# A change to a kernel

A Trainium2 kernel in Tile for eight cores. Each change is traced through the code before it is run; then its result is given, and at the end why.

## The inputs

From the reference program:

~~~python
kernel_name = 'mk_xattn_ffn_d1_seqx_r2_861f9f'
~~~

The reference program's inputs, by name, type and shape, before any split over the cores:

~~~text
x: bfloat16 [2, 2048, 512]
ctx_1024: bfloat16 [2, 77, 512]
L0_xattn_Wq: bfloat16 [512, 512]
L0_xattn_bq: bfloat16 [512]
L0_xattn_Wk: bfloat16 [512, 512]
L0_xattn_bk: bfloat16 [512]
L0_xattn_Wv: bfloat16 [512, 512]
L0_xattn_bv: bfloat16 [512]
L0_xattn_Wo: bfloat16 [512, 512]
L0_xattn_bo: bfloat16 [512]
L0_ffn_w_gate: bfloat16 [1408, 512]
L0_ffn_w_up: bfloat16 [1408, 512]
L0_ffn_w_down: bfloat16 [512, 1408]
~~~

## The kernel

This version passes the check below. Lines that stand in the diff are not repeated here, as marked.

~~~python
import numpy as np
import ml_dtypes
import concourse.bass as bass
from concourse import mybir
from concourse.libnrt import get_dma_mask_from_physical, logical_to_physical_core_id
BF = mybir.dt.bfloat16
F32 = mybir.dt.float32
F16 = mybir.dt.float16
U16 = mybir.dt.uint16
A = mybir.AluOpType
AF = mybir.ActivationFunctionType
X = mybir.AxisListType.X
_ALL = ("core_a", "core_b", "hbm")
GROUP = [list(range(8))]
P = 128
NT = 4
D = 512
S = 77
H = 16
# ... lines 20 to 25 stand in the diff
    return {
        "x": ("core_a", ("core_b", "hbm"), None),
        "ctx_1024": ("core_a", None, None),
        "L0_xattn_Wq": blk,
        "L0_xattn_Wk": blk,
        "L0_xattn_Wv": blk,
        "L0_xattn_Wo": blk,
        "L0_ffn_w_gate": rows,
        "L0_ffn_w_up": rows,
        "L0_ffn_w_down": rows,
    }
def kernel(tc, ins, outs):
    nc = tc.nc
    v, act, pe, pool = nc.vector, nc.scalar, nc.tensor, nc.gpsimd
    out = outs[0]
    x = ins["x"]
    cst_np = np.zeros((P, 128 + 4 * S + 32), np.float32)
    cst_np[:, 0:128] = np.eye(P)
    for g in range(4):
        for m in range(4):
            cst_np[32 * g + m, 128 + m * S:128 + (m + 1) * S] = -1.0
        cst_np[32 * g:32 * g + 32, 128 + 4 * S:] = np.eye(32)
    tri = np.where(np.arange(S)[None, :] > np.arange(P)[:, None], -1e30, 0.0)
    mask_np = np.zeros((8, P, 4, S), np.float32)
    for r in (0, 4):
        mask_np[r, :, 0, :] = tri
        for g in range(4):
            for c in range(3):
                mask_np[r, 32 * g:32 * g + 32, 1 + c, :] = tri[32 * c:32 * c + 32]
    cst_d = nc.inline_tensor(cst_np.astype(ml_dtypes.bfloat16), name="cst_c")
    mask_d = nc.inline_tensor(mask_np.reshape(8, P, 4 * S).astype(ml_dtypes.bfloat16), name="mask_c")
# ... lines 57 to 69 stand in the diff
        ident = cst[:, 0:128]
        negsel = cst[:, 128:128 + 4 * S].rearrange("p (m s) -> p m s", m=4)
        id32 = cst[:, 128 + 4 * S:]
        xt = cp.tile([P, NT, D], BF, name="xt")
        wa = cp.tile([P, 4, 256], BF, name="wa")
# ... lines 75 to 81 stand in the diff
        eps = cp.tile([P, 1], F32, name="eps")
# ... lines 83 to 112 stand in the diff
        pool.memset(vaug[:, :, 32:33], 1.0)
# ... lines 114 to 168 stand in the diff
            wall = wall_a[i // 2]
# ... lines 170 to 436 stand in the diff
~~~

## The check

Each version is built for the chip and then run in the instruction-level simulator with its race detector on. The run must end, and the outputs must be finite and agree with the reference within bounds. A version can fail by a data race, a semaphore race, a deadlock, NaN or inf, wrong values, a read of memory that it has not written, or a refusal by the build. The simulator fills memory that was never written with NaN and refuses most reads of bytes that still belong to an earlier tile. Tile gives a tile its slot at its first write; tiles of one tag take their slots in the order in which the code first writes them, while other ready work may be reordered; a deadlock over slots is found when the kernel is built.

## Change 1, to the kernel above

~~~diff
--- before.py
+++ after.py
@@ -20,6 +20,25 @@
 SB = 2.0 ** 14
 RND = 1.5 * 2.0 ** 32
 EPS = 1e-5
+LPOOL = ()
+HPOOL = ()
+ORDER = """
+ta0 ta1 bn0 tac0 bn1 ag0 bn2 sq0 ag1 rc0 bn3 sq1 ct ta2 xl0 ctc ag3 ta3 rc1 ag2 xt0 xl1 sq3 sq2 tac1 rc3 xt1
+rc2 xl3 xc0 xl2 xt3 wr0 xc1 xt2 xc3 K xc2 ex wr1 Q3 xb1 ws0 kc ws1 wi0 Q0 xb2 qc3 wi1 wm0 xb3 W wm1 qc0 wc1 wm2
+xb0 S3 vc Q2 wR0 mx32 wc0 mx30 Q1 qc2 wQ1 mx31 wm3 S0 qc1 wQ0 wR1 mx33 wQ2 S1 mx03 mx01 wt1 mx13 mx00 mt3 wt0
+wtc1 mx10 mx02 mc3 wtc0 mx12 E3 mx11 wQ3 S2 X31 X33 mx23 mt0 mx22 X32 mt1 mx20 X30 wd mx21 mc1 mc0 V30 wdc V31
+nr30 E1 nm30 nr31 nm31 mt2 X12 o3 mc2 X13 E2 oc3 X10 O3 X11 X21 X22 E0 X20 lb3 xr3 la3 X23 lv3 V10 lp3 X03 V11
+nr10 V20 X02 nm10 V21 ln3 nr11 X00 nr20 nm11 X01 nr21 nm20 o1 xn3 nm21 V00 V01 oc1 nr00 o2 La3 si O1 nm00 Lb3
+nr01 Lc3 nm01 oc2 Ld3 o0 Le3 xr1 O2 lb1 oc0 Lf3 la1 lv1 lp1 l3 xr2 lb2 O0 lc3 ln1 la2 lv2 xn1 lp2 G320 La1 xr0
+G300 lb0 sg32 Lb1 G311 ln2 la0 Lc1 sg30 lv0 Ld1 xn2 lp0 G301 Le1 Lf1 G331 ln0 gm30 xn0 La2 l1 G321 lc1 La0 G330
+Lb2 gm32 Lc2 G121 Lb0 sg33 Ld2 Lc0 G111 Le2 Ld0 G101 gm33 Le0 Ha31 G120 G131 Lf0 sg12 Hb31 Lf2 G100 Hc31 gm12
+G110 Hd31 sg10 He31 G130 gm10 sg11 Hf31 l0 sg13 l2 gm11 G310 lc0 gm13 lc2 Ha10 G031 sg31 Ha11 G200 G210 gm31
+sg20 Hb11 Hb10 Ha30 G230 sg21 G221 Hc10 sg23 Hb30 Hc11 G020 Hd10 Hd11 G201 He10 sg02 Hc30 G211 He11 Hd30 G001
+Hf11 gm21 G021 gm20 He30 G220 Ha20 G000 gm02 sg22 Hf30 G231 sg00 Hb20 gm22 h31 Hc20 gm23 h30 hc31 Hd20 G010
+Ha21 hc30 G030 sg01 gm00 D301 He20 sg03 Hb21 Hf10 G011 Hc21 Hf20 h11 gm01 h10 hc11 Hd21 h20 Ha00 D300 hc10 D310
+gm03 hc20 Hb00 He21 D10 Hc00 Ha01 Hf21 D20 Hd00 Hb01 yo30 Hc01 h21 He00 Hd01 D11 hc21 Hf00 He01 Hf01 h00 yo1
+D21 hc00 h01 yo2 D00 hc01 D01 D311 yo0 yo31
+"""
 def input_shard_spec():
     rows = (_ALL, None)
     blk = (("core_b", "hbm"), "core_a")
@@ -57,13 +76,10 @@
     from contextlib import ExitStack
     with ExitStack() as st:
         cp = st.enter_context(tc.sbuf_pool(name="const", bufs=1))
-        wk = st.enter_context(tc.sbuf_pool(name="work", bufs=2))
-        bank = st.enter_context(tc.psum_pool(name="bank", bufs=6))
-        mm = st.enter_context(tc.psum_pool(name="mm", bufs=2))
+        bank = st.enter_context(tc.psum_pool(name="bank", bufs=8))
         def bankt():
             return bank.tile([P, 512], F32, name="bankt")
-        def mmt():
-            return mm.tile([P, 512], F32, name="mmt")
+        mmt = bankt
         def trt():
             return bankt()[:].bitcast(BF)
         cst = cp.tile([P, 128 + 4 * S + 32], BF, name="cst")
@@ -75,7 +91,7 @@
         ctx = cp.tile([S, D], BF, name="ctx")
         bqk = cp.tile([8, 128], BF, name="bqk")
         bvb = cp.tile([S, D], BF, name="bvb")
-        bop = cp.tile([P, D], BF, name="bop")
+        bob = cp.tile([P, D], BF, name="bob")
         mask = cp.tile([P, 4, S], BF, name="mask")
         w = cp.tile([P, 2240], BF, name="w")
         gu = w[:, 0:1536].rearrange("p (g k) -> p g k", g=3)
@@ -83,30 +99,29 @@
         scr = cp.tile([P, 1], F32, name="scr")
         v.memset(eps[:], EPS)
         wg, wu, wd = ins["L0_ffn_w_gate"], ins["L0_ffn_w_up"], ins["L0_ffn_w_down"]
-        act.dma_start(out=cst[:], in_=cst_d[:, :])
-        for i, n in enumerate(("Wq", "Wk", "Wv", "Wo")):
-            nc.sync.dma_start(out=wa[:, i, :], in_=ins["L0_xattn_" + n][:, :])
-        for t in range(0, NT, 2):
-            act.dma_start(out=xt[:, t:t + 2, :], in_=x[0, t * P:(t + 2) * P, :].rearrange("(t p) d -> p t d", p=P))
+        act.dma_start(out=wa[:, 0, :], in_=ins["L0_xattn_Wq"][:, :])
         act.activation(scr[:], eps[:], AF.Sqrt)
+        nc.sync.dma_start(out=cst[:], in_=cst_d[:, :])
+        nc.sync.dma_start(out=wa[:, 1, :], in_=ins["L0_xattn_Wk"][:, :])
+        for t0, t1 in ((0, 1), (1, 2), (2, 4)):
+            nc.sync.dma_start(out=xt[:, t0:t1, :], in_=x[0, t0 * P:t1 * P, :].rearrange("(t p) d -> p t d", p=P))
+        nc.sync.dma_start(out=ctx[:], in_=ins["ctx_1024"][0])
+        for i, b in enumerate(("bq", "bk")):
+            nc.sync.dma_start(out=bqk[4 * i:4 * i + 4, :], in_=ins["L0_xattn_" + b][:].rearrange("(m p) -> m p", m=4))
+        nc.sync.dma_start(out=wa[:, 2, :], in_=ins["L0_xattn_Wv"][:, :])
+        nc.sync.dma_start(out=wa[:, 3, :], in_=ins["L0_xattn_Wo"][:, :])
         pool.memset(w[96:128, 1024:1536], 0.0)
-        pool.memset(bop[:], 0.0)
         nc.sync.dma_start(out=gu[:, 0, :], in_=wg[0:128, :])
         nc.sync.dma_start(out=gu[0:48, 1, :], in_=wg[128:176, :])
         nc.sync.dma_start(out=gu[48:128, 1, :], in_=wu[0:80, :])
         nc.sync.dma_start(out=gu[0:96, 2, :], in_=wu[80:176, :])
-        nc.sync.dma_start(out=ctx[:], in_=ins["ctx_1024"][0])
-        for i, b in enumerate(("bq", "bk")):
-            nc.sync.dma_start(out=bqk[4 * i:4 * i + 4, :], in_=ins["L0_xattn_" + b][:].rearrange("(m p) -> m p", m=4))
+        pid = nc.sync.partition_id()
+        nc.sync.dma_start(out=mask[:].rearrange("p c s -> p (c s)"),
+                          in_=mask_d[bass.ds(pid, 1), :, :].rearrange("o p s -> (o p) s"))
         nc.sync.dma_start(out=w[0:64, 1536:2240], in_=wd[:, 0:704])
         nc.sync.dma_start(out=w[64:128, 1536:2240], in_=wd[:, 704:1408])
         nc.sync.dma_start(out=bvb[:], in_=ins["L0_xattn_bv"][:].unsqueeze(0).broadcast_to([S, D]))
-        nc.sync.dma_start(out=bop[0:1, :], in_=ins["L0_xattn_bo"][:].unsqueeze(0))
-        pid = nc.sync.partition_id()
-        nc.sync.dma_start(out=mask[:].rearrange("p c s -> p (c s)"),
-                          in_=mask_d[bass.ds(pid, 1), :, :].rearrange("o p s -> (o p) s"))
-        ones = cp.tile([P, 128], BF, name="ones")
-        pool.memset(ones[:], 1.0)
+        nc.sync.dma_start(out=bob[:], in_=ins["L0_xattn_bo"][:].unsqueeze(0).broadcast_to([P, D]))
         mhalf = cp.tile([P, 1], F32, name="mhalf")
         pool.memset(mhalf[:], -0.5)
         vaug = cp.tile([S, H, 33], BF, name="vaug")
@@ -114,55 +129,40 @@
         mx = cp.tile([P, NT, 4, 32], BF, name="mx")
         pool.memset(mx[:], 0.0)
         eng = mybir.EngineType
-        slab_a = [cp.tile([P, 512], BF, name=f"slab_a{j}") for j in range(2)]
-        wall_a = [cp.tile([P, 8, 512], BF, name=f"wall_a{j}") for j in range(2)]
-        for j in range(2):
-            ps = trt()
-            for i in range(2):
-                for c in range(2):
-                    k = (i * 2 + c) * 128
-                    pe.transpose(ps[:, k:k + 128], wa[:, 2 * j + i, c * 128:(c + 1) * 128], ident)
-            act.copy(slab_a[j][:], ps[:, 0:512])
+        rot = st.enter_context(tc.sbuf_pool(name="rot", bufs=3))
+        st.enter_context(tc.manual_schedule(engines={eng.PE, eng.Activation, eng.DVE, eng.Pool}))
+        fns = {}
+        T = {}
+        def step(name):
+            def reg(f):
+                fns[name] = f
+                return f
+            return reg
         def gather(pairs):
             with tc.collective(replica_groups=GROUP, shared_outs=[d[:] for d, _ in pairs], sems=len(pairs)) as cc:
                 for (dst, src), recv in zip(pairs, cc.sems):
                     inc = cc.remote_dma_broadcast_einops(dst[:], src[:], remote_sem=recv, repeat="R p n -> S p R n")
                     cc.wait_inc(recv, inc, acquire=[dst[:]])
-        gather(list(zip(wall_a, slab_a)))
-        def ln_stats(src, mv):
-            st6 = wk.tile([P, 6], F32, name="st6")
-            v.bn_stats(st6[:], src)
-            v.bn_aggr(mv, st6[:])
-        xlnT = cp.tile([P, 4, D], BF, name="xlnT")
-        mv1 = cp.tile([P, NT, 2], F32, name="mv1")
-        sd1 = cp.tile([P, NT], F32, name="sd1")
-        rstd1 = cp.tile([P, NT], F32, name="rstd1")
-        xln = cp.tile([P, NT, D], BF, name="xln")
-        for t0 in range(0, NT, 2):
-            t1 = t0 + 2
-            for t in range(t0, t1):
-                ln_stats(xt[:, t, :], mv1[:, t, :])
-            act.activation(sd1[:, t0:t1], mv1[:, t0:t1, 1], AF.Sqrt, bias=eps[:])
-            v.reciprocal(rstd1[:, t0:t1], sd1[:, t0:t1])
-            for t in range(t0, t1):
-                v.tensor_scalar(xln[:, t, :], xt[:, t, :], mv1[:, t, 0:1], rstd1[:, t:t + 1], op0=A.subtract, op1=A.mult)
-        act.activation(scr[:], eps[:], AF.Exp)
-        for t in range(NT):
-            ps = trt()
-            for c in range(4):
-                pe.transpose(ps[:, c * 128:(c + 1) * 128], xln[:, t, c * 128:(c + 1) * 128], ident)
-            act.copy(xlnT[:, :, t * 128:(t + 1) * 128], ps[:, 0:512].rearrange("p (c n) -> p c n", c=4))
-        ctxT = cp.tile([P, 4, S], BF, name="ctxT")
-        bqkT = cp.tile([P, 8], F32, name="bqkT")
-        ps = trt()
-        for c in range(4):
-            pe.transpose(ps[:, c * 128:c * 128 + S], ctx[:, c * 128:(c + 1) * 128], ident[0:S, 0:S])
-        act.copy(ctxT[:], ps[:, 0:512].rearrange("p (c n) -> p c n", c=4)[:, :, 0:S])
-        ps = trt()
-        pe.transpose(ps[:, 0:8], bqk[:], ident[0:8, 0:8])
-        isq = float(1.0 / np.sqrt(32.0))
-        act.mul(bqkT[:, 0:4], ps[:, 0:4], isq)
-        act.copy(bqkT[:, 4:8], ps[:, 4:8])
+        def transposes(name, src, n=4):
+            T[name] = trt()
+            for c in range(n):
+                pe.transpose(T[name][:, c * 128:(c + 1) * 128], src[:, c * 128:(c + 1) * 128], ident)
+        def four(ap):
+            return ap[:, 0:512].rearrange("p (c n) -> p c n", c=4)
+        slab_a = [cp.tile([P, 512], BF, name=f"slab_a{j}") for j in range(2)]
+        wall_a = [cp.tile([P, 8, 512], BF, name=f"wall_a{j}") for j in range(2)]
+        @step("ta")
+        def _(i):
+            if i % 2 == 0:
+                T["ta", i // 2] = trt()
+            for c in range(2):
+                k = (i % 2 * 2 + c) * 128
+                pe.transpose(T["ta", i // 2][:, k:k + 128], wa[:, i, c * 128:(c + 1) * 128], ident)
+        @step("tac")
+        def _(j):
+            act.copy(slab_a[j][:], T["ta", j][:, 0:512])
+            if j:
+                gather(list(zip(wall_a, slab_a)))
         def wslice(i, kc, m=None):
             k = (i % 2 * 2 + kc % 2) * 128
             a = kc // 2 * 4
@@ -170,267 +170,296 @@
             if m is None:
                 return wall[:, a:a + 4, k:k + 128]
             return wall[:, a + m, k:k + 128]
+        xlnT = cp.tile([P, 4, D], BF, name="xlnT")
+        st1 = cp.tile([P, NT, 6], F32, name="st1")
+        mv1 = cp.tile([P, NT, 2], F32, name="mv1")
+        sd1 = cp.tile([P, NT], F32, name="sd1")
+        rstd1 = cp.tile([P, NT], F32, name="rstd1")
+        xln = cp.tile([P, NT, D], BF, name="xln")
+        step("bn")(lambda t: v.bn_stats(st1[:, t, :], xt[:, t, :]))
+        step("ag")(lambda t: v.bn_aggr(mv1[:, t, :], st1[:, t, :]))
+        step("sq")(lambda t: act.activation(sd1[:, t:t + 1], mv1[:, t, 1:2], AF.Sqrt, bias=eps[:]))
+        step("rc")(lambda t: v.reciprocal(rstd1[:, t:t + 1], sd1[:, t:t + 1]))
+        step("xl")(lambda t: v.tensor_scalar(xln[:, t, :], xt[:, t, :], mv1[:, t, 0:1], rstd1[:, t:t + 1], op0=A.subtract, op1=A.mult))
+        step("xt")(lambda t: transposes(("x", t), xln[:, t]))
+        step("xc")(lambda t: act.copy(xlnT[:, :, t * 128:(t + 1) * 128], four(T["x", t])))
+        ctxT = cp.tile([P, 4, S], BF, name="ctxT")
+        bqkT = cp.tile([P, 8], F32, name="bqkT")
+        isq = float(1.0 / np.sqrt(32.0))
+        @step("ct")
+        def _():
+            T["c"] = trt()
+            for c in range(4):
+                pe.transpose(T["c"][:, c * 128:c * 128 + S], ctx[:, c * 128:(c + 1) * 128], ident[0:S, 0:S])
+            pe.transpose(T["c"][:, 512:520], bqk[:], ident[0:8, 0:8])
+        @step("ctc")
+        def _():
+            act.copy(ctxT[:], four(T["c"])[:, :, 0:S])
+            act.copy(bqkT[:], T["c"][:, 512:520])
+        step("ex")(lambda: act.activation(scr[:], eps[:], AF.Exp))
+        step("si")(lambda: act.activation(scr[:], eps[:], AF.Silu))
         kT = cp.tile([P, 4, S], BF, name="kT")
         qT = cp.tile([P, 4, D], BF, name="qT")
-        def k_proj():
-            ps = mmt()
+        @step("K")
+        def _():
+            ps = T["K"] = mmt()
             for m in range(4):
                 for kc in range(4):
                     pe.matmul(ps[:, m * 128:m * 128 + S], wslice(1, kc, m), ctxT[:, kc, :], start=(kc == 0), stop=(kc == 3))
-            v.tensor_tensor(kT[:], ps[:].rearrange("p (m s) -> p m s", m=4)[:, :, 0:S],
-                            bqkT[:, 4:8].unsqueeze(2).broadcast_to([P, 4, S]), A.add)
-        def q_proj(m):
-            ps = mmt()
-            for kc in range(4):
-                pe.matmul(ps[:], wslice(0, kc, m), xlnT[:, kc, :], start=(kc == 0), stop=(kc == 3))
-            act.activation(qT[:, m, :], ps[:], AF.Identity, bias=bqkT[:, m:m + 1], scale=isq)
-        def v_proj():
-            ps = mmt()
+        step("kc")(lambda: v.tensor_tensor(kT[:], T["K"][:].rearrange("p (m s) -> p m s", m=4)[:, :, 0:S],
+                                           bqkT[:, 4:8].unsqueeze(2).broadcast_to([P, 4, S]), A.add))
+        @step("Q")
+        def _(t):
+            ps = T["Q", t] = mmt()
+            for m in range(4):
+                for kc in range(4):
+                    pe.matmul(ps[:, m * 128:(m + 1) * 128], wslice(0, kc, m), xlnT[:, kc, t * 128:(t + 1) * 128], start=(kc == 0), stop=(kc == 3))
+        @step("qc")
+        def _(t):
+            for m in range(4):
+                act.activation(qT[:, m, t * 128:(t + 1) * 128], T["Q", t][:, m * 128:(m + 1) * 128], AF.Identity, bias=bqkT[:, m:m + 1])
+        @step("W")
+        def _():
+            ps = T["W"] = mmt()
             for kc in range(4):
                 pe.matmul(ps[0:S, :], ctxT[:, kc, :], wslice(2, kc), start=(kc == 0), stop=(kc == 3))
-            v.tensor_tensor(vaug[:, :, 0:32], ps[0:S, :].rearrange("p (h d) -> p h d", h=H),
-                            bvb[:].rearrange("p (h d) -> p h d", h=H), A.add)
-        mT = cp.tile([P, D], BF, name="mT")
-        pT = [cp.tile([S, 4, 4, 128], BF, name=f"pT{t}") for t in range(NT)]
-        yout = cp.tile([P, NT, D], BF, name="yout")
-        rbuf = cp.tile([P, NT, 8, D], BF, name="rbuf")
-        x2b = cp.tile([P, NT, D], BF, name="x2b")
-        xqT = cp.tile([P, NT, 4, 128], BF, name="xqT")
-        ao_t, mv_t, h_t = {}, {}, {}
-        def stage_S(t):
-            tok = slice(t * 128, (t + 1) * 128)
-            ps = [bankt() for _ in range(4)]
-            if t == 0:
-                for g in range(4):
-                    pe.matmul(ps[g][:, 0:4 * S], ident, mask[:, 0].unsqueeze(1).broadcast_to([P, 4, S]), start=True, stop=False)
-            for m in range(4):
-                for g in range(4):
-                    r = slice(32 * g, 32 * g + 32)
-                    pe.matmul(ps[g][:, m * S:(m + 1) * S], qT[r, m, tok], kT[r, m, :], start=(t > 0), stop=(t > 0 or m == 3))
-            for g in range(4):
-                v.tensor_reduce(mx[:, t, g, 0:4], ps[g][:, 0:4 * S].rearrange("p (m s) -> p m s", m=4), axis=X, op=A.max)
-        def stage_s(t):
-            tok = slice(t * 128, (t + 1) * 128)
-            pt = trt()
-            pe.transpose(pt[:, 0:128], mx[:, t].rearrange("p g c -> p (g c)"), ident)
-            act.copy(mT[:, tok], pt[:, 0:128])
-        def stage_E(t):
-            tok = slice(t * 128, (t + 1) * 128)
-            rs = [slice(32 * g, 32 * g + 32) for g in range(4)]
-            ps = [bankt() for _ in range(4)]
-            for m in range(4):
-                c0 = m * 128
-                for g in range(4):
-                    pe.matmul(ps[g][0:S, c0:c0 + 128], kT[rs[g], m, :], qT[rs[g], m, tok], start=True, stop=False)
-                for g in range(4):
-                    pe.matmul(ps[g][0:S, c0:c0 + 128], negsel[rs[g], m, :], mT[rs[g], tok], start=False, stop=(t > 0))
-                if t == 0:
-                    for c in range(3):
-                        for g in range(4):
-                            pe.matmul(ps[g][0:S, c0 + 32 * c:c0 + 32 * c + 32], mask[rs[g], 1 + c, :], id32[rs[g], :],
-                                      start=False, stop=(c == 2))
-            for g in range(4):
-                act.activation(pT[t][:, g], ps[g][0:S, :].rearrange("p (m n) -> p m n", m=4), AF.Exp)
-        def stage_V(t):
-            ao = wk.tile([P, D], BF, name="ao")
-            for i in range(2):
-                ps = bankt()
-                for k in range(8):
-                    h = 8 * i + k
-                    pe.matmul(ps[:, k * 33:k * 33 + 33], pT[t][:, h % 4, h // 4, :], vaug[:, h, :], start=True, stop=True)
-                av = ps[:, 0:264].rearrange("p (h e) -> p h e", h=8)
-                rs = wk.tile([P, 8], F32, name="rs")
-                v.reciprocal(rs[:], av[:, :, 32])
-                v.tensor_tensor(ao[:, i * 256:(i + 1) * 256].rearrange("p (h d) -> p h d", h=8), av[:, :, 0:32],
-                                rs[:].unsqueeze(2).broadcast_to([P, 8, 32]), A.mult)
-            ao_t[t] = ao
-        def stage_o(t):
-            ao = ao_t[t]
-            pt = trt()
-            for c in range(4):
-                pe.transpose(pt[:, c * 128:(c + 1) * 128], ao[:, c * 128:(c + 1) * 128], ident)
-            aoT = wk.tile([P, 4, 128], BF, name="aoT")
-            act.copy(aoT[:], pt[:, 0:512].rearrange("p (c n) -> p c n", c=4))
-            ao_t[t] = aoT
-        def stage_O(t):
-            aoT = ao_t[t]
-            ps = mmt()
-            pe.matmul(ps[:], ident, xt[:, t, :], start=True, stop=False)
-            pe.matmul(ps[:], ones[:], bop[:], start=False, stop=False)
-            for kc in range(4):
-                pe.matmul(ps[:], aoT[:, kc, :], wslice(3, kc), start=False, stop=(kc == 3))
-            mv = wk.tile([P, 2], F32, name="mv2")
-            ln_stats(ps[:], mv[:])
-            ve = wk.tile([P, 1], F32, name="ve2")
-            rstd = wk.tile([P, 1], F32, name="rstd2")
-            nmr = wk.tile([P, 1], F32, name="nmr2")
-            v.tensor_scalar(ve[:], mv[:, 1:2], EPS, None, op0=A.add)
-            pool.tensor_tensor(rstd[:], ve[:], mhalf[:], A.pow)
-            v.scalar_tensor_tensor(nmr[:], mv[:, 0:1], -1.0, rstd[:], A.mult, A.mult)
-            xn = wk.tile([P, D], BF, name="xn")
-            act.activation(xn[:].rearrange("p (j b) -> p b j", j=16), ps[:].rearrange("p (b j) -> p b j", j=16),
-                           AF.Identity, bias=nmr[:], scale=rstd[:])
-            act.copy(x2b[:, t, :], ps[:])
-            mv_t[t] = xn
-        def quant(src, nrm, b, tag):
-            n = nrm * 16 * b
-            pj = "p (r j b) -> p r j b"
-            am = wk.tile([P, nrm * b], F32, name="am" + tag)
-            v.tensor_reduce(am[:].rearrange("p (r b) -> p r b", r=nrm),
-                            src.rearrange("p (r j b) -> p r b j", r=nrm, j=16), axis=X, op=A.max, apply_absolute_value=True)
-            sc = wk.tile([P, nrm * b], BF, name="sc" + tag)
-            inv = wk.tile([P, nrm * b], BF, name="inv" + tag)
-            v.tensor_scalar(sc[:], am[:], SB / 6.0, 1e-12 * SB, op0=A.mult, op1=A.max)
-            with nc.allow_low_precision(reason="block scale kept in bf16"):
-                v.reciprocal(inv[:], sc[:])
-            y = wk.tile([P, n], F16, name="y" + tag)
-            bc = lambda z: z[:].rearrange("p (r b) -> p r b", r=nrm).unsqueeze(2).broadcast_to([P, nrm, 16, b])
-            v.tensor_tensor(y[:].rearrange(pj, r=nrm, j=16), src.rearrange(pj, r=nrm, j=16), bc(inv), A.mult)
-            v.tensor_scalar(y[:].bitcast(U16), y[:].bitcast(U16), RND, -RND, op0=A.add, op1=A.add)
-            q = wk.tile([P, n], BF, name="q" + tag)
-            v.tensor_tensor(q[:].rearrange(pj, r=nrm, j=16), y[:].rearrange(pj, r=nrm, j=16), bc(sc), A.mult)
-            return q
-        def stage_L(t):
-            mv_t[t] = quant(mv_t[t][:], 1, 32, "x")
-        def stage_l(t):
-            xq = mv_t[t]
-            pt = trt()
-            for c in range(4):
-                pe.transpose(pt[:, c * 128:(c + 1) * 128], xq[:, c * 128:(c + 1) * 128], ident)
-            act.copy(xqT[:, t], pt[:, 0:512].rearrange("p (c n) -> p c n", c=4))
-        def stage_G(t, rp):
-            if rp == 0:
-                h_t[t] = [wk.tile([P, 704], BF, name=f"h{i}") for i in range(2)]
-            h = h_t[t][rp // 2]
-            pg, pu = bankt(), bankt()
-            for u, ps in enumerate((pg, pu)):
-                for kc in range(4):
-                    pe.matmul(ps[:, 0:352], xqT[:, t, kc, :],
-                              wall_g[:, 2 * rp:2 * rp + 2, kc * 352 + u * 176:kc * 352 + (u + 1) * 176],
-                              start=(kc == 0), stop=(kc == 3))
-            sg = wk.tile([P, 352], BF, name="sg")
-            act.activation(sg[:], pg[:, 0:352], AF.Silu)
-            b0 = (rp % 2) * 22
-            dst = h[:].rearrange("p (j b) -> p j b", j=16)[:, :, b0:b0 + 22].rearrange("p j b -> p b j")
-            v.tensor_tensor(dst, pu[:, 0:352].rearrange("p (b j) -> p b j", j=16),
-                            sg[:].rearrange("p (b j) -> p b j", j=16), A.mult)
-        hq_t, hT_t = {}, {}
-        def stage_H(t, i):
-            hq_t[t, i] = quant(h_t[t][i][:], 1, 44, "h")
-        def stage_h(t, i):
-            if i == 0:
-                hT_t[t] = [wk.tile([P, 5, 128], BF, name="hTa"), wk.tile([P, 6, 128], BF, name="hTb")]
-            hT = hT_t[t][i]
-            q = hq_t[t, i]
-            pt = trt()
-            if i == 0:
-                for c in range(5):
-                    pe.transpose(pt[:, c * 128:(c + 1) * 128], q[:, c * 128:(c + 1) * 128], ident)
-                act.copy(hT[:], pt[:, 0:640].rearrange("p (c n) -> p c n", n=128))
-            else:
-                q0 = hq_t[t, 0]
-                pe.transpose(pt[0:64, 0:128], q0[:, 640:704], ident)
-                pe.transpose(pt[64:128, 0:128], q[:, 0:64], ident)
-                for c in range(5):
-                    pe.transpose(pt[:, (c + 1) * 128:(c + 2) * 128], q[:, 64 + c * 128:64 + (c + 1) * 128], ident)
-                act.copy(hT[:], pt[:, 0:768].rearrange("p (c n) -> p c n", n=128))
-        dps = {}
-        def stage_D(t, i):
-            hT = hT_t[t][i]
-            if i == 0:
-                dps[t] = mmt()
-                pe.matmul(dps[t][:], ident, x2b[:, t, :], start=True, stop=False)
-            ps = dps[t]
-            n = 6 if i else 5
-            for c in range(n):
-                k = (5 * i + c) * 64
-                pe.matmul(ps[:], hT[:, c, :], wall_d[:, :, k:k + 64], start=False, stop=(i == 1 and c == n - 1))
-            if i:
-                act.copy(yout[:, t, :], ps[:])
-                send(t)
-        def send(t):
-            o = out.rearrange("a (r t p) d -> t p (a r) d", r=4, p=P)[t]
-            for arm in tc.SwitchCoreId([mybir.EngineType.Pool, mybir.EngineType.SP], n=128):
-                r = arm.logical % 8
-                base = arm.logical - r
-                tgt = logical_to_physical_core_id(base)
-                if r:
-                    cc.remote_dma(rbuf[:, t, r, :], yout[:, t, :], remote_sem=cc.sems[t], pid=tgt % 8,
-                                  routing_id=arm.pa.rid, dma_engine_mask=get_dma_mask_from_physical(int(arm) % 128, tgt))
-                else:
-                    tot = sum(get_dma_mask_from_physical(logical_to_physical_core_id(base + k), tgt).bit_count() for k in range(1, 8))
-                    cc.wait_entry_barrier(synchronizes=[rbuf[:]])
-                    cc.wait_inc(cc.sems[t], tot, acquire=[rbuf[:, t]])
-                    nc.sync.dma_start(out=o[:, 0], in_=yout[:, t, :])
-                    nc.sync.dma_start(out=o[:, 1:8], in_=rbuf[:, t, 1:8, :])
+        step("vc")(lambda: v.tensor_tensor(vaug[:, :, 0:32], T["W"][0:S, :].rearrange("p (h d) -> p h d", h=H),
+                                           bvb[:].rearrange("p (h d) -> p h d", h=H), A.add))
         nb = 140
         wam = cp.tile([P, nb], F32, name="wam")
         wsc = cp.tile([P, nb], BF, name="wsc")
         wsf = cp.tile([P, nb], F32, name="wsf")
         winv = cp.tile([P, nb], F32, name="winv")
         wy = cp.tile([P, 2240], F16, name="wy")
-        wq = cp.tile([P, 2240], BF, name="wq")
-        def wquant(b0, b1, groups):
-            c0, c1 = b0 * 16, b1 * 16
-            v.tensor_reduce(wam[:, b0:b1], w[:, c0:c1].rearrange("p (b j) -> p b j", j=16), axis=X, op=A.max,
-                            apply_absolute_value=True)
-            v.tensor_scalar(wsf[:, b0:b1], wam[:, b0:b1], SB / 6.0, 1e-12 * SB, op0=A.mult, op1=A.max)
-            v.tensor_copy(wsc[:, b0:b1], wsf[:, b0:b1])
-            v.reciprocal(winv[:, b0:b1], wsf[:, b0:b1])
-            for g0, n in groups:
-                e = slice(g0 * 16, (g0 + n) * 16)
-                v.tensor_tensor(wy[:, e].rearrange("p (j b) -> p b j", j=16), w[:, e].rearrange("p (b j) -> p b j", j=16),
-                                winv[:, g0:g0 + n].unsqueeze(2).broadcast_to([P, n, 16]), A.mult)
-            v.tensor_scalar(wy[:, c0:c1].bitcast(U16), wy[:, c0:c1].bitcast(U16), RND, -RND, op0=A.add, op1=A.add)
-            for g0, n in groups:
-                e = slice(g0 * 16, (g0 + n) * 16)
-                v.tensor_tensor(wq[:, e].rearrange("p (j b) -> p j b", j=16), wy[:, e].rearrange("p (j b) -> p j b", j=16),
-                                wsc[:, g0:g0 + n].unsqueeze(1).broadcast_to([P, 16, n]), A.mult)
+        wq = w
+        part = (slice(0, 96), slice(96, 140))
+        pcol = (slice(0, 1536), slice(1536, 2240))
+        grp = ((0, 32), (32, 32), (64, 32), (96, 44))
+        step("wr")(lambda j: v.tensor_reduce(wam[:, part[j]], w[:, pcol[j]].rearrange("p (b j) -> p b j", j=16), axis=X, op=A.max,
+                                             apply_absolute_value=True))
+        step("ws")(lambda j: v.tensor_scalar(wsf[:, part[j]], wam[:, part[j]], SB / 6.0, 1e-12 * SB, op0=A.mult, op1=A.max))
+        step("wc")(lambda j: v.tensor_copy(wsc[:, part[j]], wsf[:, part[j]]))
+        step("wi")(lambda j: v.reciprocal(winv[:, part[j]], wsf[:, part[j]]))
+        step("wR")(lambda j: v.tensor_scalar(wy[:, pcol[j]].bitcast(U16), wy[:, pcol[j]].bitcast(U16), RND, -RND, op0=A.add, op1=A.add))
+        @step("wm")
+        def _(g):
+            g0, n = grp[g]
+            e = slice(g0 * 16, (g0 + n) * 16)
+            v.tensor_tensor(wy[:, e].rearrange("p (j b) -> p b j", j=16), w[:, e].rearrange("p (b j) -> p b j", j=16),
+                            winv[:, g0:g0 + n].unsqueeze(2).broadcast_to([P, n, 16]), A.mult)
+        @step("wQ")
+        def _(g):
+            g0, n = grp[g]
+            e = slice(g0 * 16, (g0 + n) * 16)
+            v.tensor_tensor(wq[:, e].rearrange("p (j b) -> p j b", j=16), wy[:, e].rearrange("p (j b) -> p j b", j=16),
+                            wsc[:, g0:g0 + n].unsqueeze(1).broadcast_to([P, 16, n]), A.mult)
         slab_g = cp.tile([P, 1408], BF, name="slab_g")
         wall_g = cp.tile([P, 8, 1408], BF, name="wall_g")
         slab_d = cp.tile([P, 704], BF, name="slab_d")
         wall_d = cp.tile([P, 8, 704], BF, name="wall_d")
-        def w_gu():
-            for cpair in range(2):
-                ps = trt()
-                for ci in range(2):
-                    c = cpair * 2 + ci
-                    for g in range(3):
-                        n = 128 if g < 2 else 96
-                        pe.transpose(ps[:, ci * 352 + g * 128: ci * 352 + g * 128 + n],
-                                     wq[0:n, g * 512 + c * 128: g * 512 + (c + 1) * 128], ident[0:n, 0:n])
-                act.copy(slab_g[:, cpair * 704:(cpair + 1) * 704], ps[:, 0:704])
-            gather([(wall_g, slab_g)])
-        def w_dn():
+        @step("wt")
+        def _(cpair):
+            ps = T["wt", cpair] = trt()
+            for ci in range(2):
+                c = cpair * 2 + ci
+                for g in range(3):
+                    n = 128 if g < 2 else 96
+                    pe.transpose(ps[:, ci * 352 + g * 128: ci * 352 + g * 128 + n],
+                                 wq[0:n, g * 512 + c * 128: g * 512 + (c + 1) * 128], ident[0:n, 0:n])
+        @step("wtc")
+        def _(cpair):
+            act.copy(slab_g[:, cpair * 704:(cpair + 1) * 704], T["wt", cpair][:, 0:704])
+            if cpair:
+                gather([(wall_g, slab_g)])
+        @step("wd")
+        def _():
             wdq = wq[:, 1536:2240]
             ps, pt = trt(), trt()
+            T["wd"] = ps, pt
             for c in range(5):
                 pe.transpose(ps[:, c * 64:(c + 1) * 64], wdq[0:64, c * 128:(c + 1) * 128], ident[0:64, 0:64])
             pe.transpose(ps[0:64, 320:384], wdq[0:64, 640:704], ident[0:64, 0:64])
             pe.transpose(pt[64:128, 0:64], wdq[64:128, 0:64], ident[64:128, 64:128])
             for c in range(5):
                 pe.transpose(pt[:, (1 + c) * 64:(2 + c) * 64], wdq[64:128, 64 + c * 128:64 + (c + 1) * 128], ident[64:128, 64:128])
+        @step("wdc")
+        def _():
+            ps, pt = T["wd"]
             act.copy(slab_d[:, 0:320], ps[:, 0:320])
             act.copy(slab_d[0:64, 320:384], ps[0:64, 320:384])
             act.copy(slab_d[64:128, 320:384], pt[64:128, 0:64])
             act.copy(slab_d[:, 384:704], pt[:, 64:384])
             gather([(wall_d, slab_d)])
-        wquant(0, 96, ((0, 32), (32, 32), (64, 32)))
-        k_proj()
-        q_proj(0)
-        q_proj(1)
-        w_gu()
-        q_proj(2)
-        wquant(96, 140, ((96, 44),))
-        q_proj(3)
-        v_proj()
-        w_dn()
-        coll = tc.collective(replica_groups=GROUP, shared_outs=[rbuf[:]], sems=NT)
-        cc = st.enter_context(coll)
-        stages = dict(S=stage_S, s=stage_s, E=stage_E, V=stage_V, o=stage_o, O=stage_O, L=stage_L, l=stage_l,
-                      G=stage_G, H=stage_H, h=stage_h, D=stage_D)
-        order = """S0 s0 S1 E0 s1 V0 S2 E1 o0 s2 V1 O0 S3 E2 o1 L0 s3 V2 O1 E3 l0 o2 L1 G00 V3 O2 G01 l1 L2 o3 G02 O3 H00 G03 l2 L3 G10 h00 H01 G11 l3 D00 G12 h01 H10 G13 D01 G20 h10 H11 G21 D10 h11 G22 H20 D11 G23 h20 H21 G30 D20 G31 h21 H30 G32 D21 G33 h30 D30 H31 h31 D31"""
-        for step in order.split():
-            stages[step[0]](*[int(c) for c in step[1:]])
-            if step == "E3":
-                act.activation(scr[:], eps[:], AF.Silu)
+        mT = cp.tile([P, D], BF, name="mT")
+        pT = [cp.tile([S, 4, 4, 128], BF, name=f"pT{t}") for t in range(NT)]
+        rbuf = cp.tile([P, NT, 8, D], BF, name="rbuf")
+        x2b = cp.tile([P, NT, D], BF, name="x2b")
+        xqT = cp.tile([P, NT, 4, 128], BF, name="xqT")
+        tok = [slice(t * 128, (t + 1) * 128) for t in range(NT)]
+        rg = [slice(32 * g, 32 * g + 32) for g in range(4)]
+        def sb(shape, dt, name, t):
+            small = int(np.prod(shape[1:])) < 200
+            T[name, t] = cp.tile(shape, dt, name=f"{name}_{t}") if small else rot.tile(shape, dt, name=name)
+            return T[name, t]
+        @step("S")
+        def _(t):
+            ps = [bankt() for _ in range(4)]
+            for g in range(4):
+                T["S", t, g] = ps[g]
+            if t == 0:
+                for g in range(4):
+                    pe.matmul(ps[g][:, 0:4 * S], ident, mask[:, 0].unsqueeze(1).broadcast_to([P, 4, S]), start=True, stop=False)
+            for m in range(4):
+                for g in range(4):
+                    pe.matmul(ps[g][:, m * S:(m + 1) * S], qT[rg[g], m, tok[t]], kT[rg[g], m, :], start=(t > 0), stop=(t > 0 or m == 3))
+        step("mx")(lambda t, g: v.tensor_reduce(mx[:, t, g, 0:4], T["S", t, g][:, 0:4 * S].rearrange("p (m s) -> p m s", m=4),
+                                                axis=X, op=A.max))
+        step("mt")(lambda t: transposes(("m", t), mx[:, t].rearrange("p g c -> p (g c)"), 1))
+        step("mc")(lambda t: act.copy(mT[:, tok[t]], T["m", t][:, 0:128]))
+        @step("E")
+        def _(t):
+            ps = [bankt() for _ in range(4)]
+            for g in range(4):
+                T["E", t, g] = ps[g]
+            for m in range(4):
+                c0 = m * 128
+                for g in range(4):
+                    pe.matmul(ps[g][0:S, c0:c0 + 128], kT[rg[g], m, :], qT[rg[g], m, tok[t]], start=True, stop=False)
+                for g in range(4):
+                    pe.matmul(ps[g][0:S, c0:c0 + 128], negsel[rg[g], m, :], mT[rg[g], tok[t]], start=False, stop=(t > 0))
+                if t == 0:
+                    for c in range(3):
+                        for g in range(4):
+                            pe.matmul(ps[g][0:S, c0 + 32 * c:c0 + 32 * c + 32], mask[rg[g], 1 + c, :], id32[rg[g], :],
+                                      start=False, stop=(c == 2))
+        step("X")(lambda t, g: act.activation(pT[t][:, g], T["E", t, g][0:S, :].rearrange("p (m n) -> p m n", m=4), AF.Exp, scale=isq))
+        @step("V")
+        def _(t, i):
+            if i == 0:
+                sb([P, D], BF, "ao", t)
+                sb([P, H], F32, "rs", t)
+            ps = T["V", t, i] = bankt()
+            for k in range(8):
+                h = 8 * i + k
+                pe.matmul(ps[:, k * 33:k * 33 + 33], pT[t][:, h % 4, h // 4, :], vaug[:, h, :], start=True, stop=True)
+        def av(t, i):
+            return T["V", t, i][:, 0:264].rearrange("p (h e) -> p h e", h=8)
+        step("nr")(lambda t, i: v.reciprocal(T["rs", t][:, 8 * i:8 * i + 8], av(t, i)[:, :, 32]))
+        step("nm")(lambda t, i: v.tensor_tensor(T["ao", t][:, i * 256:(i + 1) * 256].rearrange("p (h d) -> p h d", h=8), av(t, i)[:, :, 0:32],
+                                                T["rs", t][:, 8 * i:8 * i + 8].unsqueeze(2).broadcast_to([P, 8, 32]), A.mult))
+        step("o")(lambda t: transposes(("o", t), T["ao", t]))
+        step("oc")(lambda t: act.copy(sb([P, 4, 128], BF, "aoT", t)[:], four(T["o", t])))
+        xb = cp.tile([P, NT, D], BF, name="xb")
+        step("xb")(lambda t: pool.tensor_tensor(xb[:, t, :], xt[:, t, :], bob[:], A.add))
+        @step("O")
+        def _(t):
+            ps = T["O", t] = mmt()
+            pe.matmul(ps[:], ident, xb[:, t, :], start=True, stop=False)
+            for kc in range(4):
+                pe.matmul(ps[:], T["aoT", t][:, kc, :], wslice(3, kc), start=False, stop=(kc == 3))
+        step("lb")(lambda t: v.bn_stats(sb([P, 6], F32, "st2", t)[:], T["O", t][:]))
+        step("la")(lambda t: v.bn_aggr(sb([P, 2], F32, "mv2", t)[:], T["st2", t][:]))
+        step("lv")(lambda t: v.tensor_scalar(sb([P, 1], F32, "ve", t)[:], T["mv2", t][:, 1:2], EPS, None, op0=A.add))
+        step("lp")(lambda t: pool.tensor_tensor(sb([P, 1], F32, "rstd2", t)[:], T["ve", t][:], mhalf[:], A.pow))
+        step("ln")(lambda t: v.scalar_tensor_tensor(sb([P, 1], F32, "nmr", t)[:], T["mv2", t][:, 0:1], -1.0, T["rstd2", t][:], A.mult, A.mult))
+        step("xn")(lambda t: act.activation(sb([P, D], BF, "xn", t)[:].rearrange("p (j b) -> p b j", j=16),
+                                            T["O", t][:].rearrange("p (b j) -> p b j", j=16),
+                                            AF.Identity, bias=T["nmr", t][:], scale=T["rstd2", t][:]))
+        step("xr")(lambda t: act.copy(x2b[:, t, :], T["O", t][:]))
+        def jb(ap):
+            return ap.rearrange("p (j b) -> p j b", j=16)
+        def bc(ap, b):
+            return ap.unsqueeze(1).broadcast_to([P, 16, b])
+        def q_steps(pref, b, src, on_pool):
+            def q0(*k):
+                v.tensor_reduce(sb([P, b], F32, pref + "am", k)[:], src(*k)[:].rearrange("p (j b) -> p b j", j=16), axis=X, op=A.max,
+                                apply_absolute_value=True)
+            def q1(*k):
+                v.tensor_scalar(sb([P, b], BF, pref + "sc", k)[:], T[pref + "am", k][:], SB / 6.0, 1e-12 * SB, op0=A.mult, op1=A.max)
+            def q2(*k):
+                with nc.allow_low_precision(reason="block scale kept in bf16"):
+                    v.reciprocal(sb([P, b], BF, pref + "iv", k)[:], T[pref + "sc", k][:])
+            def q3(*k):
+                v.tensor_tensor(jb(sb([P, 16 * b], F16, pref + "y", k)[:]), jb(src(*k)[:]), bc(T[pref + "iv", k][:], b), A.mult)
+            def q4(*k):
+                y = T[pref + "y", k][:].bitcast(U16)
+                v.tensor_scalar(y, y, RND, -RND, op0=A.add, op1=A.add)
+            def q5(*k):
+                e = pool if k[0] in on_pool else v
+                e.tensor_tensor(jb(sb([P, 16 * b], BF, pref + "q", k)[:]), jb(T[pref + "y", k][:]), bc(T[pref + "sc", k][:], b), A.mult)
+            for n, f in enumerate((q0, q1, q2, q3, q4, q5)):
+                step(f"{pref}{'abcdef'[n]}")(f)
+        q_steps("L", 32, lambda t: T["xn", t], LPOOL)
+        step("l")(lambda t: transposes(("l", t), T["Lq", (t,)]))
+        step("lc")(lambda t: act.copy(xqT[:, t], four(T["l", t])))
+        @step("G")
+        def _(t, rp, u):
+            if rp % 2 == 0 and u == 0:
+                sb([P, 704], BF, "h", (t, rp // 2))
+            ps = T["G", t, rp, u] = bankt()
+            for kc in range(4):
+                pe.matmul(ps[:, 0:352], xqT[:, t, kc, :],
+                          wall_g[:, 2 * rp:2 * rp + 2, kc * 352 + u * 176:kc * 352 + (u + 1) * 176],
+                          start=(kc == 0), stop=(kc == 3))
+        step("sg")(lambda t, rp: act.activation(sb([P, 352], BF, "sg", (t, rp))[:], T["G", t, rp, 0][:, 0:352], AF.Silu))
+        @step("gm")
+        def _(t, rp):
+            b0 = (rp % 2) * 22
+            dst = jb(T["h", (t, rp // 2)][:])[:, :, b0:b0 + 22].rearrange("p j b -> p b j")
+            v.tensor_tensor(dst, T["G", t, rp, 1][:, 0:352].rearrange("p (b j) -> p b j", j=16),
+                            T["sg", (t, rp)][:].rearrange("p (b j) -> p b j", j=16), A.mult)
+        q_steps("H", 44, lambda t, i: T["h", (t, i)], HPOOL)
+        @step("h")
+        def _(t, i):
+            q = T["Hq", (t, i)]
+            pt = T["ht", t, i] = trt()
+            if i == 0:
+                for c in range(5):
+                    pe.transpose(pt[:, c * 128:(c + 1) * 128], q[:, c * 128:(c + 1) * 128], ident)
+            else:
+                pe.transpose(pt[0:64, 0:128], T["Hq", (t, 0)][:, 640:704], ident)
+                pe.transpose(pt[64:128, 0:128], q[:, 0:64], ident)
+                for c in range(5):
+                    pe.transpose(pt[:, (c + 1) * 128:(c + 2) * 128], q[:, 64 + c * 128:64 + (c + 1) * 128], ident)
+        step("hc")(lambda t, i: act.copy(sb([P, 6, 128], BF, "hT", (t, i))[:, 0:5 + i],
+                                         T["ht", t, i][:, 0:640 + 128 * i].rearrange("p (c n) -> p c n", n=128)))
+        @step("D")
+        def _(t, i, c=None):
+            cols = slice(0, D) if c is None else slice(c * 256, c * 256 + 256)
+            nblk = slice(0, 8) if c is None else slice(4 * c, 4 * c + 4)
+            if i == 0:
+                T["D", t, c] = mmt()
+            ps = T["D", t, c][:, 0:cols.stop - cols.start]
+            for b in range(5 + i):
+                k = (5 * i + b) * 64
+                pe.matmul(ps, T["hT", (t, i)][:, b, :], wall_d[:, nblk, k:k + 64], start=(i == 0 and b == 0), stop=(i == 1 and b == 5))
+        @step("yo")
+        def _(t, c=None):
+            cols = slice(0, D) if c is None else slice(c * 256, c * 256 + 256)
+            y = cp.tile([P, cols.stop - cols.start], BF, name=f"y{t}_{c}")
+            v.tensor_tensor(y[:], T["D", t, c][:, 0:cols.stop - cols.start], x2b[:, t, cols], A.add)
+            send(t, c or 0, cols, y)
+        coll = tc.collective(replica_groups=GROUP, shared_outs=[rbuf[:]], sems=NT + 1)
+        cc_out = []
+        def send(t, k, cols, y):
+            if not cc_out:
+                cc_out.append(st.enter_context(coll))
+            cc = cc_out[0]
+            sem = cc.sems[t + k]
+            o = out.rearrange("a (r t p) d -> t p (a r) d", r=4, p=P)[t]
+            for arm in tc.SwitchCoreId([eng.Pool, eng.SP], n=128):
+                r = arm.logical % 8
+                base = arm.logical - r
+                tgt = logical_to_physical_core_id(base)
+                if r:
+                    cc.remote_dma(rbuf[:, t, r, cols], y[:], remote_sem=sem, pid=tgt % 8,
+                                  routing_id=arm.pa.rid, dma_engine_mask=get_dma_mask_from_physical(int(arm) % 128, tgt))
+                else:
+                    tot = sum(get_dma_mask_from_physical(logical_to_physical_core_id(base + j), tgt).bit_count() for j in range(1, 8))
+                    cc.wait_entry_barrier(synchronizes=[rbuf[:]])
+                    cc.wait_inc(sem, tot, acquire=[rbuf[:, t, :, cols]])
+                    nc.sync.dma_start(out=o[:, 0, cols], in_=y[:])
+                    nc.sync.dma_start(out=o[:, 1:8, cols], in_=rbuf[:, t, 1:8, cols])
+        for item in ORDER.split():
+            name = item.rstrip("0123456789")
+            fns[name](*[int(c) for c in item[len(name):]])
~~~

### Trace

1. The diff, in order.
 - `ORDER`, `LPOOL` and `HPOOL` are new. A token string now drives every step.
 - PSUM: the pools of 6 and 2 become one `bank` pool with `bufs=8`, and `mmt = bankt`.
 - `bop` and `ones` go. `bob` [P, 512] is broadcast-loaded.
 - DMA queues are rearranged, and `xt` loads in three pieces.
 - The `wk` pool goes. `rot` (3 bufs) and a `manual_schedule` over PE, Activation, DVE and Pool come in.
 - `isq` moves from the q projection to the Exp. Q is computed per token tile.
 - `wq = w` makes weight quantisation in place.
 - The residual and bias enter through `xb`. The second residual is added in `yo`.
 - `slab_g` and `slab_d` are filled by `wtc` and `wdc`, which also call `gather`.
 - `send` takes column ranges, with `sems=NT + 1`.

2. Does the token parser match the step signatures? `item.rstrip("0123456789")` turns `D301` into D(3,0,1), `G320` into G(3,2,0), `yo31` into yo(3,1) and `K` into K(). All fit. Send semaphores are `t + k`: 0, 1, 2, 3 and, for `yo31`, 4. Five exist, so the indices are in range.

3. Do eight banks suffice? A bank lives from its PE step to its last reader.
 - At `S3`: W plus four, 5 live. `vc` leaves 4, and `mx32 mx30 mx31` shrink it further.
 - At `S0`: S33, Q1 and four, 6 live. `qc1` and `mx33` leave 4, and `S1` makes exactly 8.
 - `mx03 mx01` leave 6, `wt1` 7, `mx13 mx00` 5, `mt3` 6, `wt0` 7.
 - Later `E3` gives 5 and `S2`, after `mx11`, gives 8. `X31 X33` free two.
 - At `E2` 7, at `E0` 7, at `V20` 7. The G phase peaks at about 6.
 
 Never nine, so the bank pool closes.

4. Can `rot` with three slots lock?
 - h: `gm30`, `gm32`, `gm12` fill three. `Hd31` precedes `gm10` on DVE and frees one. `Hd20` precedes `gm00`.
 - sg: `sg20 sg21 sg23` are live when `sg02` comes. ACT waits for `gm21`, which needs `G211` and `sg21`, neither behind `sg02`.
 - hT: `hc31 hc30 hc11`, then `D300` frees (3,0) for `hc10`. `hc20` waits for `D10`, which needs only `hc10`. (3,1) stays until `D311`, but slots come from a free pool.
 - Hy: `Hd10 Hd11 Hd30` make three, and `Hf11` follows before another `Hd`.
 
 No cycle appears.

5. Is moving `isq` consistent? `qT` is now q plus an unscaled bias, since `act.copy(bqkT[:], T["c"][:, 512:520])` copies all eight columns. The maximum in `mT` is of unscaled scores, and `AF.Exp, scale=isq` scales the difference. The −1e30 mask stays hugely negative after the factor. The algebra closes.

6. Are the merged PSUM groups safe? In `Q`, four groups of 128 columns run one after another in one bank. Each `start` clears bits over the bank, as the Trainium skill's PSUM page says, but not data, and the earlier group has already finished. `K` works likewise. In `E`, the m groups are also closed in turn per bank.

7. Does `wq = w` overwrite unread data? `wr0 wr1` and `wm0 wm1 wm2` precede `wQ1`. `wm3` precedes `wQ3`. `wQ` reads `wy` and `wsc`, with `wR0` and `wc0` before `wQ1`. Each group's `w` is read by `wm` before its `wQ` writes it, so this holds.

8. Is every gather's source complete at the call? `tac` has `if j: gather(...)`, and `ORDER` puts `tac0` before `tac1`, so both `slab_a` tiles are written. `wdc` fills columns 0:320, 320:384 in two halves, and 384:704, then gathers: complete.

9. The same question for `wtc`: `act.copy(slab_g[:, cpair * 704:(cpair + 1) * 704], ...)`, then `if cpair: gather([(wall_g, slab_g)])`. The tokens read `wt1 mx13 mx00 mt3 wt0`, then `wtc1 mx10 mx02 mc3 wtc0`. So cpair = 1 comes first: columns 704:1408 are written and the whole `slab_g[:]` is broadcast. Only afterwards does `wtc0` write columns 0:704. Could tracing order it otherwise? Dependencies follow the code's order, so `wtc0` is a write after the gather's read and cannot feed it. Does anything else write columns 0:704 earlier? `slab_g` is created in the `const` pool with `bufs=1`, and no memset or other step names it. In the old code the `cpair` loop ran 0 then 1 before the gather, and that order is lost.

10. What is consumed? `wall_g[:, 2 * rp:2 * rp + 2, kc * 352 + u * 176:...]` with kc 0 and 1 reads columns 0:704 of every rank's slab. `slab_g` has a location of its own, never written there, so the simulator's fill is NaN. `G320` multiplies it, and `sg32`, `gm32` and the H and D steps carry it to the output. No later gather refreshes `wall_g`.

11. Remaining places, briefly. V follows all four X for each t. `h31` follows `Hf30` and `Hf31`, and `h01` follows `Hf00` and `Hf01`. `xb` adds SBUF operands on Pool, which is legal. `yo` takes one PSUM operand on DVE, which is legal. SBUF use comes to about 195 KiB with `rot`, below the roughly 208 KiB usable.

12. Weighing. Banks, rotating slots and aliasing close. The early broadcast of `slab_g` is certain on every schedule and on every core. It is a read of unwritten bytes, but in fresh memory whose fill is NaN, not bytes of an earlier tile. The forecast is therefore NaN spreading from the gate/up matmuls, with a report of the unwritten read itself as the alternative.

Verdict before the run: it produces NaN or inf (chance of passing: 4 in 100).

### Result

The version read memory that it had not written, or went out of bounds.

~~~text
concourse.bass_interp.WorkerFailure: Worker process crashed during simulation: 1 (exit code 1), 5 (exit code 1)
Worker 1 raised RuntimeError: Attempt to read data for sbuf tensor slab_g_166 (id: 39) accessed memory that's partially uninitialized
(The other workers' errors are in this exception's `raised`, and on stderr.)
~~~

## Trying a fix

Step 9 found it. Workers 1 and 5 crashed; worker 1's message names `slab_g_166` (id: 39), partially uninitialized: `ORDER` runs `wtc1` before `wtc0`, so the gather under `if cpair:` reads columns 0:704 unwritten. The gather must follow the later copy, `wtc0`; moving its condition keeps `ORDER`.

~~~diff
--- before.py
+++ after.py
@@ -270,5 +270,5 @@
         def _(cpair):
             act.copy(slab_g[:, cpair * 704:(cpair + 1) * 704], T["wt", cpair][:, 0:704])
-            if cpair:
+            if not cpair:
                 gather([(wall_g, slab_g)])
         @step("wd")
~~~

At `wtc0` both copies are traced, 0:704 and 704:1408, so the broadcast depends on all 1408 columns. It still precedes `wdc` and every `G` step, on every core alike, and uses no new bank, slot or byte. `tac` and `wdc` already gather after their last copy. The remaining risk is a fault that the early crash hid, such as a race in `send` or wrong values; recounting the quantisation order and the slots of `h` shows none. Chance of passing: 88 in 100.

The patched version passed the check.

The run confirms the cause: with the gather at `wtc0`, all 1408 columns of `slab_g` are written before the broadcast, and the check passes, though the patched version was not run on a chip. The patch cures the fault and gives up nothing of the change. It still fixes the gather to one index, so an `ORDER` with `wtc0` first would bring the fault back. `tac` with `if j:` depends on its order likewise.

## Why change 1 failed

Every byte of the source of a `repeat=` broadcast like this gather's needs an earlier write; the rule comes from the code and the message. The original kernel was protected by its loop `for cpair in range(2)`, which filled both halves before the gather.

A chip would be harmed too (not run): unwritten bytes would reach `wall_g` columns 0:704, which the G matmuls read for `kc` 0 and 1.

The trace in hindsight. The forecast named the wrong first failure, though the cause was right. Step 9 decided it, with the `wtc1`, `wtc0` order and the lost loop.

Step 12 is false where it says "The forecast is therefore NaN spreading from the gate/up matmuls". The checker refused the read of `slab_g` by the broadcast, before any matmul consumed `wall_g`; the unwritten read that the step kept as "the alternative" was the outcome. Step 10 errs the same way where it has `G320` multiply the fill and later steps carry it to the output: the run ended at the send.

The bank walk of step 3 recounts to 8 at `S1` and 8 at `S2`, and the slot claims of step 4 hold. The patched version keeps those lines, so its simulator pass bears out both for the build and the simulator.

To carry over. When a loop is split into steps called from an order string, check that a send triggered by a fixed index comes after the steps that first write each part of what it reads; an unwritten source of a `repeat=` broadcast, as here, is refused at the send's own read, before NaN spreads.
